# A change to a kernel

A Trainium2 kernel in Tile. Each change is traced through the code before it is run; then its result is given, and at the end why.

## The inputs

From the reference program:

~~~python
kernel_name = 'mk_sandwich_d1_jaxref_r8_55a8c5'
~~~

The reference program's inputs, by name, type and shape:

~~~text
L0_attn_x: float32 [4, 1024, 256]
L0_attn_W_qkv: float32 [8192, 256]
L0_attn_W_z: float32 [4096, 256]
L0_attn_W_b: float32 [32, 256]
L0_attn_W_a: float32 [32, 256]
L0_attn_W_out: float32 [256, 4096]
L0_attn_conv_w: float32 [8192, 4]
L0_attn_dt_bias: float32 [32]
L0_attn_A_log: float32 [32]
L0_attn_norm_w: float32 [128]
L0_ffn_lut: float32 [16]
L0_ffn_gate_idx: int32 [688, 256]
L0_ffn_up_idx: int32 [688, 256]
L0_ffn_down_idx: int32 [256, 688]
~~~

## The kernel

This version passes the check below. Parts that the changes do not touch are left out, as marked.

~~~python
from contextlib import ExitStack
from heapq import heapify, heappop, heappush
from itertools import chain
import concourse.bass as bass
import concourse.tile as tile
from concourse import mybir
from concourse._compat import with_exitstack
F32 = mybir.dt.float32
I32 = mybir.dt.int32
AF = mybir.ActivationFunctionType
ALU = mybir.AluOpType
P = 128
B, S, HID = 4, 1024, 256
NK, NV, D = 16, 32, 128
KCONV = 4
H = KCONV - 1
KEY, VAL = NK * D, NV * D
NT = B * S
NTILE = NT // P
KC = HID // P
HG = 4
NG = NV // HG
MG = HG // 2
C = 64
NPAIR = B // 2
NCH = S // C
BT = 2 * C
SB = 8
NSB = NTILE // SB
BS = 32
INTER, NLUT = 688, 16
LN_EPS, RMS_EPS, NRM2_MIN = 1e-5, 1e-6, 1e-24
LOG1P_SERIES = 1 / 64
BIG = 1e30
PIECE = 344
END = object()
OUT_LAG = 5
COMPUTE = {
# ... lines 39 to 43 left out
I_TILES = [(i, min(P, INTER - i)) for i in range(0, INTER, P)]
def bc(ap, shape):
    return ap.to_broadcast(shape)
@with_exitstack
# ... lines 48 to 64 left out
):
    nc = tc.nc
    V, A, G_, T_ = nc.vector, nc.scalar, nc.gpsimd, nc.tensor
    const = ctx.enter_context(tc.tile_pool(name="const", bufs=1))
    big = ctx.enter_context(tc.tile_pool(name="big", bufs=1))
    dram = ctx.enter_context(tc.tile_pool(name="dram", bufs=1, space=bass.MemoryType.DRAM))
    psum = ctx.enter_context(tc.tile_pool(name="psum", bufs=4, space=bass.MemoryType.PSUM))
    psum2 = ctx.enter_context(tc.tile_pool(name="psum2", bufs=2, space=bass.MemoryType.PSUM))
    def bank(name):
        return psum.tile([P, 512], F32, tag="ps", name=name)
    def two_banks(name):
        return psum2.tile([P, 2, 512], F32, tag="pp", name=name)
    def filled(name, val, cols=P):
        t = const.tile([P, cols], F32, name=name)
        G_.memset(t, val)
        return t
    def select(t, base, mult, pattern, op=ALU.is_ge):
        G_.affine_select(
            out=t, in_=t, compare_op=op, fill=0.0, base=base, pattern=pattern, channel_multiplier=mult
        )
    ones = filled("ones", 1.0, BS)
    ident = filled("ident", 1.0)
    select(ident, 0, 1, [[-1, P]], ALU.is_equal)
    triu = filled("triu", 1.0)
    select(triu, 0, -1, [[1, P]])
    G_.memset(triu[0:C, C:P], 0.0)
    slow = filled("slow", 1.0)
    select(slow, -1, 1, [[-1, P]])
    G_.memset(slow[C:P, 0:C], 0.0)
    triuc = const.tile([P, C], F32, name="triuc")
    for ab in range(2):
        half = slice(ab * C, (ab + 1) * C)
        G_.tensor_copy(triuc[half, :], triu[half, half])
    rsqrt = filled("rsqrt", -0.5, 1)
    above = const.tile([P, C], F32, name="above")
    G_.tensor_scalar(above, triuc, -1.0, BIG, ALU.add, ALU.mult)
    cw = const.tile([P, (2 * KEY + VAL) // P, KCONV], F32, name="cw")
    nc.sync.dma_start(cw, convw)
    nw = const.tile([P, 1], F32, name="nw")
    nc.sync.dma_start(nw, normw)
    lutb = const.tile([P, NLUT], F32, name="lutb")
    nc.sync.dma_start(lutb, lut.to_broadcast([P, NLUT]))
    xnT = big.tile([P, KC, B, H + S], F32, name="xnT")
    G_.memset(xnT[:, :, :, 0:H], 0.0)
    def by_rows(ps, rhs, ti):
        n, p = divmod(ti, NPAIR)
        for kc in range(KC):
            for ab in range(2):
                T_.matmul(
                    ps[ab * C : (ab + 1) * C, :],
                    lhsT=xnT[:, kc, 2 * p + ab, H + n * C : H + (n + 1) * C],
                    rhs=rhs(kc),
                    start=kc == 0,
                    stop=kc == KC - 1,
                )
    wgu_d = dram.tile([2, HID, INTER], F32, name="wgu_d")
    wd_d = dram.tile([INTER, HID], F32, name="wd_d")
    acc_d = dram.tile([NTILE, P, HID], F32, name="acc_d")
    DK = 6 * NTILE * HG
    dk_d = dram.tile([NG, P, DK], F32, name="dk_d")
    rows_d = dram.tile([NG, 2, NTILE * HG, C], F32, name="rows_d")
    def rows_of(t, n0, n, p, ab):
        r = (2 * p + ab) * S + n0 * C
        return t[r : r + n * C, :].rearrange("(n t) d -> t n d", t=C)
    def tile_rows(xt, p, ab):
        return xt.rearrange("q (n p) d -> q n p d", p=NPAIR)[ab * C : (ab + 1) * C, :, p, :]
    def layer_norm_stats(pool, src, n, tag):
        mv = pool.tile([P, n, 2], F32, tag=f"mv{tag}", name=f"mv{tag}")
        for i in range(n):
            st = pool.tile([P, 6], F32, tag=f"st{tag}", name=f"st{tag}")
            V.bn_stats(st, src(i))
            V.bn_aggr(mv[:, i, :], st)
        r = pool.tile([P, n], F32, tag=f"r{tag}", name=f"r{tag}")
        G_.tensor_scalar_add(r, mv[:, :, 1], LN_EPS)
        G_.tensor_tensor(r, r, bc(rsqrt, [P, n]), ALU.pow)
        return mv, r
    def normed_to(dst, src, mv, r, i):
        V.tensor_scalar(dst, src, mv[:, i, 0:1], r[:, i : i + 1], ALU.subtract, ALU.mult)
    def transposed(dst, srcs):
        for kc in range(KC):
            pt = bank("pt")
            for i, src in enumerate(srcs):
                T_.transpose(pt[:, i * P : (i + 1) * P], src[:, kc * P : (kc + 1) * P], ident)
            to = dst(kc)
            A.copy(to, pt if len(to.shape) == 2 else pt.rearrange("p (n b t) -> p n b t", n=2, b=B))
    with tc.tile_pool(name="pre", bufs=2) as pre, tc.tile_pool(name="gates", bufs=1) as gp:
        wb = gp.tile([P, KC, 2 * NV], F32, name="wb")
        nc.sync.dma_start(wb, wba.rearrange("(c p) n -> p c n", p=P))
        dtr = gp.tile([P, NV], F32, name="dtr")
        nc.sync.dma_start(dtr, dtb.to_broadcast([P, NV]))
        nea = gp.tile([P, NV], F32, name="nea")
        nc.sync.dma_start(nea, alog.to_broadcast([P, NV]))
        ba = gp.tile([P, NTILE, 2 * NV], F32, name="ba")
        sel = []
        for ab in range(2):
            rows = gp.tile([P, P], F32, name=f"sel{ab}")
            G_.memset(rows, 0.0)
            G_.memset(rows[ab * C : (ab + 1) * C, :], 1.0)
            sel.append(rows)
        for s in range(NSB):
            xt = pre.tile([P, SB, HID], F32, name="xt")
            for p in range(NPAIR):
                for ab in range(2):
                    nc.sync.dma_start(tile_rows(xt, p, ab), rows_of(x, 4 * s, 4, p, ab))
            mv, r = layer_norm_stats(pre, lambda i: xt[:, i, :], SB, "a")
            for i in range(SB):
                normed_to(xt[:, i, :], xt[:, i, :], mv, r, i)
            for h in range(2):
                at = H + (4 * s + 2 * h) * C
                transposed(
                    lambda kc: xnT[:, kc, :, at : at + BT].rearrange("p b (n t) -> p n b t", n=2),
                    [xt[:, 4 * h + i, :] for i in range(4)],
                )
            pg = bank("pg")
            for i in range(SB):
                by_rows(pg[:, i * 64 : (i + 1) * 64], lambda kc: wb[:, kc, :], s * SB + i)
            A.copy(ba[:, s * SB : (s + 1) * SB, :], pg.rearrange("p (t n) -> p t n", n=64))
        full = [P, NTILE, NV]
        gl = gp.tile(full, F32, name="gl")
        beta = gp.tile(full, F32, name="beta")
        A.activation(beta, ba[:, :, 0:NV], AF.Sigmoid)
        A.activation(nea, nea, AF.Exp)
        V.tensor_scalar_mul(nea, nea, -1.0)
        y = gp.tile(full, F32, name="y")
        u = gp.tile(full, F32, name="u")
        w = gp.tile(full, F32, name="w")
        d = gp.tile(full, F32, name="d")
        l = gp.tile(full, F32, name="l")
        V.tensor_tensor(y, ba[:, :, NV:], bc(dtr.unsqueeze(1), full), ALU.add)
        A.activation(u, y, AF.Abs)
        A.activation(u, u, AF.Exp, scale=-1.0)
        V.tensor_scalar_add(w, u, 1.0)
        A.activation(l, w, AF.Ln)
        V.tensor_scalar(d, w, -1.0, LOG1P_SERIES / 2, ALU.add, ALU.max)
        V.reciprocal(d, d)
        V.tensor_mul(l, l, d)
        V.tensor_mul(l, l, u)
        V.tensor_scalar(w, u, -1 / 4, 1 / 3, ALU.mult, ALU.add)
        V.tensor_mul(w, w, u)
        V.scalar_tensor_tensor(w, w, -1 / 2, u, ALU.add, ALU.mult)
        V.scalar_tensor_tensor(w, w, 1.0, u, ALU.add, ALU.mult)
        V.tensor_sub(l, l, w)
        V.scalar_tensor_tensor(l, u, LOG1P_SERIES, l, ALU.is_gt, ALU.mult)
        V.tensor_add(l, l, w)
        V.tensor_scalar_max(y, y, 0.0)
        V.tensor_add(y, y, l)
        V.tensor_tensor(gl, y, bc(nea.unsqueeze(1), full), ALU.mult)
        nth = NTILE * HG
        for g in range(NG):
            hs = slice(g * HG, (g + 1) * HG)
            dk = pre.tile([P, DK], F32, tag="dk", name="dk")
            ps = bank("pgate")
            for i, lhs in enumerate((triu, slow)):
                T_.matmul(ps[:, i * nth : (i + 1) * nth], lhsT=lhs, rhs=gl[:, :, hs], start=True, stop=True)
            A.activation(dk[:, 0 : 2 * nth], ps[:, 0 : 2 * nth], AF.Exp)
            V.tensor_copy(dk[:, 2 * nth : 3 * nth], ps[:, 0:nth])
            ps = bank("pgate")
            for ab in range(2):
                T_.matmul(
                    ps[:, ab * nth : (ab + 1) * nth], lhsT=sel[ab], rhs=gl[:, :, hs], start=True, stop=True
                )
            el = dk[:, 4 * nth : 6 * nth].rearrange("p (t a h) -> p a t h", a=2, h=HG)
            A.activation(el, ps[:, 0 : 2 * nth].rearrange("p (a t h) -> p a t h", a=2, h=HG), AF.Exp)
            V.tensor_copy(dk[:, 3 * nth : 4 * nth].rearrange("p (t h) -> p t h", h=HG), beta[:, :, hs])
            ps = bank("prow")
            T_.transpose(ps[:, :P], dk[:, 2 * nth : 3 * nth], ident)
            rows = pre.tile([P, P], F32, tag="rows", name="rows")
            A.copy(rows, ps[:, :P])
            for ab in range(2):
                nc.sync.dma_start(rows_d[g, ab], rows[:, ab * C : (ab + 1) * C])
            nc.sync.dma_start(dk_d[g], dk)
    def lut_pieces(pool):
        jobs = []
        for n, idx in ((0, gidx), (1, uidx)):
            for r in range(KC):
                for h in range(INTER // PIECE):
                    rows, cols = slice(r * P, (r + 1) * P), slice(h * PIECE, (h + 1) * PIECE)
                    jobs.append((idx[rows, cols], wgu_d[n, rows, cols], P, PIECE))
        for r, n in I_TILES:
            jobs.append((didx[r : r + n, :], wd_d[r : r + n, :], n, HID))
        for src, dst, n, cols in jobs:
            ix = pool.tile([P, PIECE], I32, tag="lx", name="lx")
            w = pool.tile([P, PIECE], F32, tag="lw", name="lw")
            nc.sync.dma_start(ix[:n, :cols], src)
            for e in range(NLUT):
                t = pool.tile([P, PIECE], F32, tag="lt", name="lt") if e else None
                o = t if e else w
                G_.tensor_scalar(
                    o[:n, :cols], ix[:n, :cols], float(e), lutb[:n, e : e + 1], ALU.is_equal, ALU.mult
                )
                if e:
                    G_.tensor_add(w[:n, :cols], w[:n, :cols], t[:n, :cols])
                yield
            nc.sync.dma_start(dst, w[:n, :cols])
    with ExitStack() as main:
        w1 = main.enter_context(tc.tile_pool(name="w1", bufs=1))
        w2 = main.enter_context(tc.tile_pool(name="w2", bufs=2))
        sc = main.enter_context(tc.tile_pool(name="sc", bufs=1))
        sd = main.enter_context(tc.tile_pool(name="sd", bufs=5, space=bass.MemoryType.DRAM))
        pieces = lut_pieces(sc)
        def t4(name, bufs=1):
            return sc.tile([P, HG, P], F32, tag=name, name=name, bufs=bufs)
        h4 = [P, HG, P]
        def as4(ps):
            return ps.rearrange("p (h i) -> p h i", h=HG)
        NZ = 3
        zeroed = {}
        for name in ("ue", "ae"):
            zeroed[name] = [w1.tile(h4, F32, tag=f"{name}{i}", name=name) for i in range(NZ)]
            for t in zeroed[name]:
                G_.memset(t, 0.0)
        NQ = SB * HG * 2 // 4
        pads = [w1.tile([P, NQ, P], F32, tag=f"pad{i}", name="pad") for i in range(2)]
        for t in pads:
            G_.memset(t, 0.0)
        states = [w1.tile([P, 2, HG, P], F32, tag=f"S{p}", name="S") for p in range(NPAIR)]
        wsrc = wqkv.rearrange("(c p) (n i) -> p c n i", p=P, i=P)
        w_qk, w_v, w_z, w_o, dks = {}, {}, {}, {}, {}
        def load_qk(g):
            wq = w1.tile([P, KC, 2 * MG, P], F32, tag="wq", name="wq")
            for j, at in enumerate((MG * g, NK + MG * g)):
                for kc in range(KC):
                    nc.sync.dma_start(wq[:, kc, MG * j : MG * (j + 1), :], wsrc[:, kc, at : at + MG, :])
            w_qk[g] = wq
            dk = w2.tile([P, DK], F32, tag="dkm", name="dkm")
            nc.sync.dma_start(dk, dk_d[g])
            nth = NTILE * HG
            views = [dk[:, i * nth : (i + 1) * nth].rearrange("p (t h) -> p t h", h=HG) for i in range(4)]
            views.append(dk[:, 4 * nth :].rearrange("p (t a h) -> p t a h", a=2, h=HG))
            dks[g] = views
        def load_v(g):
            wv = w1.tile([P, KC, HG, P], F32, tag="wv", name="wv")
            at = 2 * NK + HG * g
            for kc in range(KC):
                nc.sync.dma_start(wv[:, kc, :, :], wsrc[:, kc, at : at + HG, :])
            w_v[g] = wv
        def load_z(g):
            rows = slice(g * HG * P, (g + 1) * HG * P)
            wzs = w1.tile([P, KC, HG * P], F32, tag="wzs", name="wzs")
            nc.sync.dma_start(wzs, wz[:, rows].rearrange("(c p) n -> p c n", p=P))
            w_z[g] = wzs
        def load_o(g):
            rows = slice(g * HG * P, (g + 1) * HG * P)
            wo = w1.tile([P, HG, HID], F32, tag="wo", name="wo")
            nc.sync.dma_start(wo, wout[rows, :].rearrange("(h p) n -> p h n", p=P))
            G_.tensor_scalar_mul(wo, wo, nw)
            w_o[g] = wo
        class Super:
            def __init__(self, n):
                self.g, self.s = divmod(n, NSB)
                self.t0 = self.s * SB
                self.first = self.s == 0
                self.last = self.s == NSB - 1
                self.qk, self.qku, self.vt, self.cores, self.rr, self.exp = {}, {}, {}, {}, {}, {}
        supers = [Super(n) for n in range(NG * NSB)]
        def channel(k, blk, n, far):
            last = k.last and blk == 1
            if n < 2 * MG:
                m, j = divmod(n, 2)
                if n == 0:
                    k.qk[blk] = [
                        w1.tile([P, 2, NPAIR, 2, 2, C], F32, tag=f"qk{i}", name=f"qk{i}", bufs=2)
                        for i in range(MG)
                    ]
                    if blk == 0:
                        k.qkd = sd.tile([SB, P, MG, 2, 2 * C], F32, tag="qkd", name="qkd")
                    if k.g not in w_qk:
                        load_qk(k.g)
                wt = w_qk[k.g][:, :, MG * j + m, :]
                ch = (NK if j else 0) + MG * k.g + m
                dst = k.qk[blk][m][:, :, :, 1 - j, :, :]
            else:
                h = n - 2 * MG
                if h == 0:
                    k.vt[blk] = [
                        w1.tile([P, 512], F32, tag="vt", name="vt", bufs=2 * HG) for _ in range(HG)
                    ]
                    if k.g not in w_v:
                        load_v(k.g)
                wt = w_v[k.g][:, :, h, :]
                ch = 2 * NK + HG * k.g + h
                dst = k.vt[blk][h].rearrange("p (n q a t) -> p n q a t", n=2, q=NPAIR, a=2)
            ps = two_banks("pp").rearrange("p q (a t) -> p (q a) t", a=2)
            c0 = (k.t0 // NPAIR + 2 * blk) * C
            for p in range(NPAIR):
                for kc in range(KC):
                    T_.matmul(
                        ps[:, 2 * p : 2 * p + 2, : H + BT],
                        lhsT=wt[:, kc, :],
                        rhs=xnT[:, kc, 2 * p : 2 * p + 2, c0 : c0 + H + BT],
                        start=kc == 0,
                        stop=kc == KC - 1,
                    )
            if last and k.g + 1 < NG:
                if n == 2 * MG - 1:
                    load_qk(k.g + 1)
                if n == 2 * MG + HG - 1:
                    load_v(k.g + 1)
            cv = sc.tile([P, B, BT], F32, tag="cv", name="cv", bufs=3)
            A.activation(cv, ps[:, :, H : H + BT], AF.Copy, scale=cw[:, ch, H : H + 1])
            yield far
            for i in reversed(range(H)):
                V.scalar_tensor_tensor(cv, ps[:, :, i : i + BT], cw[:, ch, i : i + 1], cv, ALU.mult, ALU.add)
                if i == H - 1:
                    yield 1
            yield 2
            A.activation(dst, cv.rearrange("p (q a) (n t) -> p n q a t", a=2, n=2), AF.Silu)
            if n < 2 * MG:
                nc.sync.dma_start(
                    k.qkd[4 * blk : 4 * blk + 4, :, m, 1 - j, :].rearrange("u p t -> p u t"),
                    dst.rearrange("p n q a t -> p (n q) (a t)"),
                )
        def norms(k, blk):
            if blk == 0:
                k.n2 = w2.tile([P, SB, MG, 2], F32, tag="n2", name="n2", bufs=5)
                k.cc = w2.tile([P, SB, HG], F32, tag="cc", name="cc", bufs=5)
                k.ncd = w2.tile([P, SB, HG], F32, tag="ncd", name="ncd", bufs=5)
                k.ms = w2.tile([P, SB, HG], F32, tag="ms", name="ms", bufs=5)
                k.ltd = sd.tile([P, SB, HG, C], F32, tag="ltd", name="ltd")
                k.atd = sd.tile([P, SB, HG, C], F32, tag="atd", name="atd")
                k.vd, k.vtd = (sd.tile([P, BS, BS], F32, tag=f"vd{i}", name="vd") for i in range(2))
                k.nd = sd.tile([P, NQ, BS], F32, tag="nd", name="nd")
            us = slice(4 * blk, 4 * blk + 4)
            squares = []
            for m in range(MG):
                for j in range(2):
                    src = k.qk[blk][m][:, :, :, j, :, :].rearrange("p n q a t -> p (n q) (a t)")
                    sq = sc.tile([P, 4, P], F32, tag="sq", name="sq", bufs=4)
                    A.activation(sq, src, AF.Square)
                    squares.append(sq)
                yield
            ps = bank("pn")
            for q, sq in enumerate(squares):
                T_.matmul(
                    ps[q * BS : (q + 1) * BS, :],
                    lhsT=ones,
                    rhs=sq.rearrange("p i t -> p (i t)"),
                    start=True,
                    stop=True,
                )
            nT = sc.tile([P, 4, P], F32, tag="sq", name="nT", bufs=4)
# ... lines 406 to 416 left out
            rk = w2.tile([P, 4, MG], F32, tag="rk", name="rk")
# ... lines 418 to 428 left out
        def roots(k):
            k.nnk = w2.tile([P, SB, MG], F32, tag="nnk", name="nnk", bufs=5)
            A.activation(k.nnk, k.n2[:, :, :, 0], AF.Sqrt)
            A.mul(k.nnk, k.nnk, -1.0)
            yield
        def scores(k, blk):
# ... lines 435 to 437 left out
            for u0 in us:
                th = (k.t0 + u0) * HG
                dc = sc.tile(sh, F32, tag="dc", name="dc", bufs=2)
# ... lines 441 to 457 left out
            for n, (u0, dc) in enumerate(zip(us, dcs)):
# ... lines 459 to 473 left out
                for name, j, dst in (("lT", 0, k.ltd), ("aT", 1, k.atd)):
                    o = sc.tile(sh, F32, tag=name, name=name)
# ... lines 476 to 482 left out
        def invert(k):
            lb = sc.tile([P, BS, BS], F32, tag="lb", name="lb")
# ... lines 485 to 488 left out
            v = sc.tile([P, BS, BS], F32, tag="v", name="v")
            G_.memset(v, 0.0)
            G_.memset(v.rearrange("p c i -> p (c i)")[:, :: BS + 1], 1.0)
            yield
            for j in range(BS - 1):
                w = BS - 1 - j
                sh = [P, j + 1, w]
                t = sc.tile([P, BS * BS // 4], F32, tag="rank1", name="rank1", bufs=2)
                t = t[:, : (j + 1) * w].rearrange("p (c i) -> p c i", i=w)
                V.tensor_tensor(t, bc(v[:, 0 : j + 1, j : j + 1], sh), bc(lb[:, j : j + 1, j + 1 :], sh), ALU.mult)
                V.tensor_tensor(v[:, 0 : j + 1, j + 1 :], v[:, 0 : j + 1, j + 1 :], t, ALU.subtract)
                if j < BS - 2:
                    yield
            nc.sync.dma_start(k.vd, v)
            k.lb, k.v = lb, v
        def build(k):
            pad1, pad2 = pads
            mt = sc.tile([P, NQ, BS], F32, tag="mt", name="mt")
# ... lines 507 to 532 left out
            m1 = sc.tile([P, NQ, BS], F32, tag="m1", name="m1")
# ... lines 534 to 546 left out
            nb = sc.tile([P, NQ, BS], F32, tag="mt", name="nb")
            A.activation(nb, ps.rearrange("p (w i) -> p w i", i=BS), AF.Copy, scale=-1.0)
            nc.sync.dma_start(k.nd, nb)
        def expand(k, u):
            at = (supers.index(k) * SB + u) % NZ
            ue, ae = (zeroed[name][at] for name in ("ue", "ae"))
            for q in range(4):
                rows = slice(q * BS, (q + 1) * BS)
                src = k.vd[q * BS + u * HG : q * BS + (u + 1) * HG, :, :]
                nc.sync.dma_start(ue[rows, :, rows], src.rearrange("h c i -> c h i"))
            for ab in range(2):
                a0 = ab * C
                lo, hi = slice(a0, a0 + BS), slice(a0 + BS, a0 + C)
                hb, w = divmod(u * HG, NQ)
                q = slice((2 * ab + hb) * BS, (2 * ab + hb + 1) * BS)
                nc.sync.dma_start(ue[lo, :, hi], k.nd[q, w : w + HG, :])
                half = slice(a0, a0 + C)
                nc.sync.dma_start(ae[half, :, half], k.atd[half, u, :, :])
            k.exp[u] = ue, ae
            qku = sc.tile([P, MG, 2, 2, C], F32, tag="qku", name="qku", bufs=2)
            nc.sync.dma_start(qku.rearrange("p m j a t -> p m j (a t)"), k.qkd[u])
            k.qku[u] = qku
        def step(k, u):
# ... lines 570 to 575 left out
            S_ = states[p]
# ... lines 577 to 606 left out
            ue, ae = k.exp.pop(u)
            def applied(w, src, name):
                ps = bank(name)
                for h in range(HG):
                    T_.matmul(as4(ps)[:, h, :], lhsT=w[:, h, :], rhs=src[:, h, :], start=True, stop=True)
                return ps
# ... lines 613 to 615 left out
            if not last:
# ... lines 617 to 621 left out
                kt = sc.tile([P, MG, P], F32, tag="kt", name="kt")
# ... lines 623 to 636 left out
            junk = sc.tile([P, P], F32, tag="junk", name="junk")
# ... lines 638 to 654 left out
        def rms(k, blk):
            us = slice(4 * blk, 4 * blk + 4)
            rr = w2.tile([P, 4, HG], F32, tag="rr", name="rr", bufs=3)
            eq = w2.tile([P, 4, MG], F32, tag="eq", name="eq")
# ... lines 659 to 672 left out
        def project_out(k, u):
# ... lines 674 to 676 left out
            ac = sc.tile([P, HID], F32, tag="ac", name="ac", bufs=3)
# ... lines 678 to 706 left out
            if end:
                load_o(k.g + 1)
        def drain(*gens):
            for gen in gens:
                for _ in gen:
                    pass
        place, due, count = 0, [], 0
        def resume(gen):
            nonlocal count
            wait = next(gen, None)
            if wait:
                heappush(due, (place + wait, count, gen))
                count += 1
        def go(gen):
            nonlocal place
            late = [entry for entry in due if entry[2] is gen]
            while late:
                due.remove(late[0])
                heapify(due)
                resume(gen)
                late = [entry for entry in due if entry[2] is gen]
            if gen is not None:
                resume(gen)
            place += 1
            while due and due[0][0] <= place:
                resume(heappop(due)[2])
        load_qk(0)
        load_v(0)
        load_z(0)
        load_o(0)
        older, gated, started = None, None, {}
        def work(kind, n, *args):
            if not 0 <= n < len(supers):
                return None
            key = (kind, n, *args)
            if key not in started:
                started[key] = kind(supers[n], *args)
            return started[key]
        LQ = 2 * SB + 5
        LV = SB // 2
        SLOTS = [
# ... lines 748 to 756 left out
        NU = NTILE // 4
        row2 = [P, 2, HID]
        def raw(tag, bufs, shape=h4):
            return w1_or_sc[tag].tile(shape, F32, tag=tag, name=tag, bufs=bufs)
# ... lines 761 to 777 left out
        def weights_ffn():
            ffn["wgu"] = [
                t.rearrange("p w i -> p (w i)")[:, : KC * INTER].rearrange("p (c i) -> p c i", c=KC) for t in pads
            ]
            for n in range(2):
                nc.sync.dma_start(ffn["wgu"][n], wgu_d[n].rearrange("(c p) i -> p c i", p=P))
        def last_ffn():
            flat = lambda t: t.rearrange("p " + " ".join("abcde"[: len(t.shape) - 1]) + " -> p (" + " ".join("abcde"[: len(t.shape) - 1]) + ")")
            hs = [raw("vt", 2 * HG, [P, 512]) for _ in range(2 * HG)] + [flat(raw("cv", 3, [P, B, BT])) for _ in range(3)]
            ffn["h"] = hs + [flat(raw("x0", 1))]
            ffn["y"] = [flat(raw("core", OUT_LAG)).rearrange("p (i d) -> p i d", d=HID) for _ in range(4)]
        def rows2(name, v, ring):
            pair = [ffn[name][(2 * v + i) % (2 * ring)] for i in range(2)]
            return pair, [pair[i // 2][:, i % 2, :] for i in range(4)]
        def chunk_rows(t, n, ab):
            return t.rearrange("(p b t) d -> b t p d", p=NPAIR, b=2)[ab, n * C : (n + 1) * C]
        def fetch(v):
            xt, _ = rows2("x", v, 4)
            acb, _ = rows2("a", v, 2)
            for i in range(2):
                for ab in range(2):
                    nc.sync.dma_start(xt[i][ab * C : (ab + 1) * C], chunk_rows(x, 2 * v + i, ab))
                at = 4 * v + 2 * i
                nc.sync.dma_start(acb[i], acc_d[at : at + 2].rearrange("t p d -> p t d"))
        def prepared(v):
# ... lines 803 to 808 left out
            for i in range(4):
                normed_to(acb[i], acb[i], mv, r, i)
                G_.tensor_add(xt[i], xt[i], acb[i])
            yield
            mv, r = layer_norm_stats(w2, lambda i: xt[i], 4, "c")
            yield
            for i in range(4):
                normed_to(acb[i], xt[i], mv, r, i)
            yield
            at = H + v * BT
            for kc in range(KC):
                pt = bank("pt")
# ... lines 821 to 841 left out
        def down(v, i):
            _, y = rows2("y", v, 2)
            py = bank("py")
            for n, (_, k) in enumerate(I_TILES):
                T_.matmul(
                    py[:, :HID],
                    lhsT=ffn["h"][v % 2 * len(I_TILES) + n][:k, i * P : (i + 1) * P],
                    rhs=ffn["wd"][n // 4][:k, n % 4, :],
                    start=n == 0,
                    stop=n == len(I_TILES) - 1,
                )
            A.copy(y[i], py[:, :HID])
        def ended(v, tiles):
            _, y = rows2("y", v, 2)
            xp, xt = rows2("x", v, 4)
            mv, r = layer_norm_stats(w2, lambda i: y[tiles[i]], len(tiles), f"d{len(tiles)}")
            yield
            for n, i in enumerate(tiles):
                normed_to(y[i], y[i], mv, r, n)
                G_.tensor_add(xt[i], xt[i], y[i])
                if i % 2:
                    for ab in range(2):
                        nc.sync.dma_start(chunk_rows(out, 2 * v + i // 2, ab), xp[i // 2][ab * C : (ab + 1) * C])
            yield
        def early_ffn():
            begin_ffn()
            gens = [prepared(v) for v in range(2)]
            for gen in gens:
                next(gen)
            yield
            for gen in gens:
                while next(gen, END) is not END:
                    yield
            gens = [prepared(v) for v in range(2, 4)]
            weights_ffn()
            for gen in gens:
                next(gen)
            yield
            for two in range(5):
                for gen in gens:
                    next(gen, None)
                yield
        EARLY = len(supers) * SB - 16
        early = early_ffn()
        units = [(k, u) for k in supers for u in range(SB)]
        with tc.manual_schedule(engines=COMPUTE):
            for s in range(-LQ, len(units)):
                n, i = divmod(s, SB)
                nq, iq = divmod(s + LQ, SB)
                nv, iv = divmod(s + LV, SB)
                gens = {}
                newer = step(*units[s]) if s >= 0 else None
                for c in "01234":
                    gens["N" + c], gens["O" + c] = newer, older
                gens["J"] = older
                gens["T"] = gens["U"] = gated
                gated = project_out(*units[s - OUT_LAG]) if s >= OUT_LAG else None
                gens["Z"] = gated
                if 0 <= nv < len(supers):
                    gens["A"] = channel(supers[nv], iv // 4, 2 * MG + iv % 4, 2)
                if nq < len(supers):
                    gens["B"] = channel(supers[nq], iq // 4, iq % 4, 1)
                inv = work(invert, nq - 1 if iq >= 4 else nq - 2)
                made = work(build, nq - 2)
                root = [work(rms, *divmod(s // 4 - 1, 2))] + ([work(roots, n + 1)] if i == 4 else [])
                ahead = units[s + 1] if 0 <= s + 1 < len(units) else None
                if ahead and ahead[1]:
                    expand(*ahead)
                for name in SLOTS[iq].split():
# ... lines 911 to 922 left out
                    elif c == "s":
                        gen = work(scores, *divmod(block, 2))
                    elif c == "b":
                        gen = made
                    else:
                        gen = gens.get(name)
                    go(gen)
                    if name == "O4":
                        next(pieces, None)
                        if ahead and not ahead[1]:
                            expand(*ahead)
                if inv and iq == 2:
                    drain(inv)
                older = newer
                if s >= EARLY:
                    next(early, None)
            drain(older)
            drain(rms(supers[-1], 1))
            drain(*(gen for _, _, gen in sorted(due)))
            drain(early)
            last_ffn()
            rest = [gated] + [project_out(*unit) for unit in units[len(units) - OUT_LAG :]]
# ... lines 945 to 983 left out
):
# ... lines 985 to 1005 left out
    for name, v in ins.items():
        v = np.ascontiguousarray(v)
        arrays[f"in_{name}"] = v
        args.append(
            nc.dram_tensor(f"in_{name}", v.shape, mybir.dt.from_np(v.dtype), kind="ExternalInput").ap()
        )
    args.append(nc.dram_tensor("out_y", (NT, HID), F32, kind="ExternalOutput").ap())
# ... lines 1013 to 1017 left out
~~~

## The check

Each version is built for the chip and then run in the instruction-level simulator with its race detector on. The run must end, and the outputs must be finite and agree with the reference within bounds. A version can fail by a data race, a semaphore race, a deadlock, NaN or inf, wrong values, a read of memory that it has not written, or a refusal by the build. The simulator fills memory that was never written with NaN and refuses most reads of bytes that still belong to an earlier tile. Tile gives a tile its slot at its first write; tiles of one tag take their slots in the order in which the code first writes them, while other ready work may be reordered; a deadlock over slots is found when the kernel is built.

## Change 1, to the kernel above

~~~diff
--- before.py
+++ after.py
@@ -82,7 +82,7 @@
         G_.affine_select(
             out=t, in_=t, compare_op=op, fill=0.0, base=base, pattern=pattern, channel_multiplier=mult
         )
-    ones = filled("ones", 1.0, BS)
+    ones = filled("ones", 1.0)
     ident = filled("ident", 1.0)
     select(ident, 0, 1, [[-1, P]], ALU.is_equal)
     triu = filled("triu", 1.0)
@@ -99,11 +99,8 @@
     above = const.tile([P, C], F32, name="above")
     G_.tensor_scalar(above, triuc, -1.0, BIG, ALU.add, ALU.mult)
     cw = const.tile([P, (2 * KEY + VAL) // P, KCONV], F32, name="cw")
-    nc.sync.dma_start(cw, convw)
     nw = const.tile([P, 1], F32, name="nw")
-    nc.sync.dma_start(nw, normw)
     lutb = const.tile([P, NLUT], F32, name="lutb")
-    nc.sync.dma_start(lutb, lut.to_broadcast([P, NLUT]))
     xnT = big.tile([P, KC, B, H + S], F32, name="xnT")
     G_.memset(xnT[:, :, :, 0:H], 0.0)
     def by_rows(ps, rhs, ti):
@@ -121,13 +118,7 @@
     wd_d = dram.tile([INTER, HID], F32, name="wd_d")
     acc_d = dram.tile([NTILE, P, HID], F32, name="acc_d")
     DK = 6 * NTILE * HG
-    dk_d = dram.tile([NG, P, DK], F32, name="dk_d")
     rows_d = dram.tile([NG, 2, NTILE * HG, C], F32, name="rows_d")
-    def rows_of(t, n0, n, p, ab):
-        r = (2 * p + ab) * S + n0 * C
-        return t[r : r + n * C, :].rearrange("(n t) d -> t n d", t=C)
-    def tile_rows(xt, p, ab):
-        return xt.rearrange("q (n p) d -> q n p d", p=NPAIR)[ab * C : (ab + 1) * C, :, p, :]
     def layer_norm_stats(pool, src, n, tag):
         mv = pool.tile([P, n, 2], F32, tag=f"mv{tag}", name=f"mv{tag}")
         for i in range(n):
@@ -140,99 +131,6 @@
         return mv, r
     def normed_to(dst, src, mv, r, i):
         V.tensor_scalar(dst, src, mv[:, i, 0:1], r[:, i : i + 1], ALU.subtract, ALU.mult)
-    def transposed(dst, srcs):
-        for kc in range(KC):
-            pt = bank("pt")
-            for i, src in enumerate(srcs):
-                T_.transpose(pt[:, i * P : (i + 1) * P], src[:, kc * P : (kc + 1) * P], ident)
-            to = dst(kc)
-            A.copy(to, pt if len(to.shape) == 2 else pt.rearrange("p (n b t) -> p n b t", n=2, b=B))
-    with tc.tile_pool(name="pre", bufs=2) as pre, tc.tile_pool(name="gates", bufs=1) as gp:
-        wb = gp.tile([P, KC, 2 * NV], F32, name="wb")
-        nc.sync.dma_start(wb, wba.rearrange("(c p) n -> p c n", p=P))
-        dtr = gp.tile([P, NV], F32, name="dtr")
-        nc.sync.dma_start(dtr, dtb.to_broadcast([P, NV]))
-        nea = gp.tile([P, NV], F32, name="nea")
-        nc.sync.dma_start(nea, alog.to_broadcast([P, NV]))
-        ba = gp.tile([P, NTILE, 2 * NV], F32, name="ba")
-        sel = []
-        for ab in range(2):
-            rows = gp.tile([P, P], F32, name=f"sel{ab}")
-            G_.memset(rows, 0.0)
-            G_.memset(rows[ab * C : (ab + 1) * C, :], 1.0)
-            sel.append(rows)
-        for s in range(NSB):
-            xt = pre.tile([P, SB, HID], F32, name="xt")
-            for p in range(NPAIR):
-                for ab in range(2):
-                    nc.sync.dma_start(tile_rows(xt, p, ab), rows_of(x, 4 * s, 4, p, ab))
-            mv, r = layer_norm_stats(pre, lambda i: xt[:, i, :], SB, "a")
-            for i in range(SB):
-                normed_to(xt[:, i, :], xt[:, i, :], mv, r, i)
-            for h in range(2):
-                at = H + (4 * s + 2 * h) * C
-                transposed(
-                    lambda kc: xnT[:, kc, :, at : at + BT].rearrange("p b (n t) -> p n b t", n=2),
-                    [xt[:, 4 * h + i, :] for i in range(4)],
-                )
-            pg = bank("pg")
-            for i in range(SB):
-                by_rows(pg[:, i * 64 : (i + 1) * 64], lambda kc: wb[:, kc, :], s * SB + i)
-            A.copy(ba[:, s * SB : (s + 1) * SB, :], pg.rearrange("p (t n) -> p t n", n=64))
-        full = [P, NTILE, NV]
-        gl = gp.tile(full, F32, name="gl")
-        beta = gp.tile(full, F32, name="beta")
-        A.activation(beta, ba[:, :, 0:NV], AF.Sigmoid)
-        A.activation(nea, nea, AF.Exp)
-        V.tensor_scalar_mul(nea, nea, -1.0)
-        y = gp.tile(full, F32, name="y")
-        u = gp.tile(full, F32, name="u")
-        w = gp.tile(full, F32, name="w")
-        d = gp.tile(full, F32, name="d")
-        l = gp.tile(full, F32, name="l")
-        V.tensor_tensor(y, ba[:, :, NV:], bc(dtr.unsqueeze(1), full), ALU.add)
-        A.activation(u, y, AF.Abs)
-        A.activation(u, u, AF.Exp, scale=-1.0)
-        V.tensor_scalar_add(w, u, 1.0)
-        A.activation(l, w, AF.Ln)
-        V.tensor_scalar(d, w, -1.0, LOG1P_SERIES / 2, ALU.add, ALU.max)
-        V.reciprocal(d, d)
-        V.tensor_mul(l, l, d)
-        V.tensor_mul(l, l, u)
-        V.tensor_scalar(w, u, -1 / 4, 1 / 3, ALU.mult, ALU.add)
-        V.tensor_mul(w, w, u)
-        V.scalar_tensor_tensor(w, w, -1 / 2, u, ALU.add, ALU.mult)
-        V.scalar_tensor_tensor(w, w, 1.0, u, ALU.add, ALU.mult)
-        V.tensor_sub(l, l, w)
-        V.scalar_tensor_tensor(l, u, LOG1P_SERIES, l, ALU.is_gt, ALU.mult)
-        V.tensor_add(l, l, w)
-        V.tensor_scalar_max(y, y, 0.0)
-        V.tensor_add(y, y, l)
-        V.tensor_tensor(gl, y, bc(nea.unsqueeze(1), full), ALU.mult)
-        nth = NTILE * HG
-        for g in range(NG):
-            hs = slice(g * HG, (g + 1) * HG)
-            dk = pre.tile([P, DK], F32, tag="dk", name="dk")
-            ps = bank("pgate")
-            for i, lhs in enumerate((triu, slow)):
-                T_.matmul(ps[:, i * nth : (i + 1) * nth], lhsT=lhs, rhs=gl[:, :, hs], start=True, stop=True)
-            A.activation(dk[:, 0 : 2 * nth], ps[:, 0 : 2 * nth], AF.Exp)
-            V.tensor_copy(dk[:, 2 * nth : 3 * nth], ps[:, 0:nth])
-            ps = bank("pgate")
-            for ab in range(2):
-                T_.matmul(
-                    ps[:, ab * nth : (ab + 1) * nth], lhsT=sel[ab], rhs=gl[:, :, hs], start=True, stop=True
-                )
-            el = dk[:, 4 * nth : 6 * nth].rearrange("p (t a h) -> p a t h", a=2, h=HG)
-            A.activation(el, ps[:, 0 : 2 * nth].rearrange("p (a t h) -> p a t h", a=2, h=HG), AF.Exp)
-            V.tensor_copy(dk[:, 3 * nth : 4 * nth].rearrange("p (t h) -> p t h", h=HG), beta[:, :, hs])
-            ps = bank("prow")
-            T_.transpose(ps[:, :P], dk[:, 2 * nth : 3 * nth], ident)
-            rows = pre.tile([P, P], F32, tag="rows", name="rows")
-            A.copy(rows, ps[:, :P])
-            for ab in range(2):
-                nc.sync.dma_start(rows_d[g, ab], rows[:, ab * C : (ab + 1) * C])
-            nc.sync.dma_start(dk_d[g], dk)
     def lut_pieces(pool):
         jobs = []
         for n, idx in ((0, gidx), (1, uidx)):
@@ -271,12 +169,8 @@
         zeroed = {}
         for name in ("ue", "ae"):
             zeroed[name] = [w1.tile(h4, F32, tag=f"{name}{i}", name=name) for i in range(NZ)]
-            for t in zeroed[name]:
-                G_.memset(t, 0.0)
         NQ = SB * HG * 2 // 4
         pads = [w1.tile([P, NQ, P], F32, tag=f"pad{i}", name="pad") for i in range(2)]
-        for t in pads:
-            G_.memset(t, 0.0)
         states = [w1.tile([P, 2, HG, P], F32, tag=f"S{p}", name="S") for p in range(NPAIR)]
         wsrc = wqkv.rearrange("(c p) (n i) -> p c n i", p=P, i=P)
         w_qk, w_v, w_z, w_o, dks = {}, {}, {}, {}, {}
@@ -286,12 +180,6 @@
                 for kc in range(KC):
                     nc.sync.dma_start(wq[:, kc, MG * j : MG * (j + 1), :], wsrc[:, kc, at : at + MG, :])
             w_qk[g] = wq
-            dk = w2.tile([P, DK], F32, tag="dkm", name="dkm")
-            nc.sync.dma_start(dk, dk_d[g])
-            nth = NTILE * HG
-            views = [dk[:, i * nth : (i + 1) * nth].rearrange("p (t h) -> p t h", h=HG) for i in range(4)]
-            views.append(dk[:, 4 * nth :].rearrange("p (t a h) -> p t a h", a=2, h=HG))
-            dks[g] = views
         def load_v(g):
             wv = w1.tile([P, KC, HG, P], F32, tag="wv", name="wv")
             at = 2 * NK + HG * g
@@ -309,6 +197,107 @@
             nc.sync.dma_start(wo, wout[rows, :].rearrange("(h p) n -> p h n", p=P))
             G_.tensor_scalar_mul(wo, wo, nw)
             w_o[g] = wo
+        wb = sc.tile([P, MG, P], F32, tag="kt", name="wb")[:, :KC, : 2 * NV]
+        dtr = w1.tile([P, NV], F32, name="dtr")
+        nea = w1.tile([P, NV], F32, name="nea")
+        ba = w1.tile([P, NTILE, 2 * NV], F32, name="ba")
+        def chunk_rows(t, n, ab):
+            return t.rearrange("(p b t) d -> b t p d", p=NPAIR, b=2)[ab, n * C : (n + 1) * C]
+        def first_norm(v):
+            xt = []
+            for n in range(2):
+                t = t4("core", OUT_LAG).rearrange("p h i -> p (h i)").rearrange("p (i d) -> p i d", d=HID)
+                for ab in range(2):
+                    nc.sync.dma_start(t[ab * C : (ab + 1) * C], chunk_rows(x, 2 * v + n, ab))
+                xt += [t[:, i, :] for i in range(2)]
+            yield
+            mv, r = layer_norm_stats(w2, lambda i: xt[i], 4, "b")
+            for i in range(4):
+                normed_to(xt[i], xt[i], mv, r, i)
+            yield
+            at = H + v * BT
+            for kc in range(KC):
+                pt = bank("pt")
+                for i in range(4):
+                    T_.transpose(pt[:, i * P : (i + 1) * P], xt[i][:, kc * P : (kc + 1) * P], ident)
+                A.copy(
+                    xnT[:, kc, :, at : at + BT].rearrange("p b (n t) -> p n b t", n=2),
+                    pt.rearrange("p (n b t) -> p n b t", n=2, b=B),
+                )
+            pg = bank("pg")
+            for i in range(4):
+                by_rows(pg[:, i * 2 * NV : (i + 1) * 2 * NV], lambda kc: wb[:, kc, :], 4 * v + i)
+            A.copy(ba[:, 4 * v : 4 * v + 4, :], pg[:, : 8 * NV].rearrange("p (t n) -> p t n", t=4))
+            yield
+        def gates(g, t0, t1):
+            nth = NTILE * HG
+            if t0 == 0:
+                dk = w2.tile([P, DK], F32, tag="dkm", name="dkm")
+                views = [dk[:, i * nth : (i + 1) * nth].rearrange("p (t h) -> p t h", h=HG) for i in range(4)]
+                views.append(dk[:, 4 * nth :].rearrange("p (t a h) -> p t a h", a=2, h=HG))
+                dks[g] = views
+                dk_of[g] = dk
+            dk = dk_of[g]
+            n = (t1 - t0) * HG
+            hs = slice(g * HG, (g + 1) * HG)
+            sh = [P, t1 - t0, HG]
+            def th(t):
+                return t.rearrange("p (t h) -> p t h", h=HG)
+            y, u, w, beta = (dk[:, i * nth + t0 * HG : i * nth + t1 * HG] for i in range(4))
+            last = dk[:, 4 * nth + 2 * t0 * HG : 4 * nth + 2 * t1 * HG]
+            d, l = last[:, :n], last[:, n:]
+            V.tensor_tensor(th(y), ba[:, t0:t1, NV + g * HG : NV + (g + 1) * HG], bc(dtr[:, hs].unsqueeze(1), sh), ALU.add)
+            yield
+            A.activation(u, y, AF.Abs)
+            A.activation(u, u, AF.Exp, scale=-1.0)
+            A.activation(th(beta), ba[:, t0:t1, hs], AF.Exp, scale=-1.0)
+            if g == 0 and t0 == 0:
+                A.activation(nea, nea, AF.Exp)
+            yield
+            V.tensor_scalar_add(w, u, 1.0)
+            V.tensor_scalar_add(beta, beta, 1.0)
+            V.reciprocal(beta, beta)
+            if g == 0 and t0 == 0:
+                V.tensor_scalar_mul(nea, nea, -1.0)
+            yield
+            A.activation(l, w, AF.Ln)
+            yield
+            V.tensor_scalar(d, w, -1.0, LOG1P_SERIES / 2, ALU.add, ALU.max)
+            V.reciprocal(d, d)
+            V.tensor_mul(l, l, d)
+            V.tensor_mul(l, l, u)
+            V.tensor_scalar(w, u, -1 / 4, 1 / 3, ALU.mult, ALU.add)
+            V.tensor_mul(w, w, u)
+            yield
+            V.scalar_tensor_tensor(w, w, -1 / 2, u, ALU.add, ALU.mult)
+            V.scalar_tensor_tensor(w, w, 1.0, u, ALU.add, ALU.mult)
+            V.tensor_sub(l, l, w)
+            V.scalar_tensor_tensor(l, u, LOG1P_SERIES, l, ALU.is_gt, ALU.mult)
+            V.tensor_add(l, l, w)
+            V.scalar_tensor_tensor(l, y, 0.0, l, ALU.max, ALU.add)
+            V.tensor_tensor(th(l), th(l), bc(nea[:, hs].unsqueeze(1), sh), ALU.mult)
+            yield
+            ps = bank("pgate")
+            for i, lhs in enumerate((triu, slow)):
+                T_.matmul(ps[:, i * n : (i + 1) * n], lhsT=lhs, rhs=l, start=True, stop=True)
+            sums = [bank("pgate")[:, :n] for _ in range(2)]
+            for ab, to in enumerate(sums):
+                half = slice(ab * C, (ab + 1) * C)
+                T_.matmul(to, lhsT=ones[half, :], rhs=l[half], start=True, stop=True)
+            two = dk[:, 0 : 2 * nth].rearrange("p (s x) -> p s x", s=2)[:, :, t0 * HG : t1 * HG]
+            A.activation(two, ps[:, : 2 * n].rearrange("p (s x) -> p s x", s=2), AF.Exp)
+            for ab, to in enumerate(sums):
+                A.activation(last.rearrange("p (t a h) -> p t a h", a=2, h=HG)[:, :, ab, :], th(to), AF.Exp)
+            V.tensor_copy(w, ps[:, 0:n])
+            yield
+            ps = bank("prow")
+            T_.transpose(ps[:n, :P], w, ident)
+            rows = sc.tile([P, P], F32, tag="rows", name="rows")
+            A.copy(rows[:n], ps[:n, :P])
+            for ab in range(2):
+                nc.sync.dma_start(rows_d[g, ab, t0 * HG : t1 * HG], rows[:n, ab * C : (ab + 1) * C])
+            yield
+        dk_of = {}
         class Super:
             def __init__(self, n):
                 self.g, self.s = divmod(n, NSB)
@@ -362,11 +351,17 @@
                     load_v(k.g + 1)
             cv = sc.tile([P, B, BT], F32, tag="cv", name="cv", bufs=3)
             A.activation(cv, ps[:, :, H : H + BT], AF.Copy, scale=cw[:, ch, H : H + 1])
-            yield far
-            for i in reversed(range(H)):
-                V.scalar_tensor_tensor(cv, ps[:, :, i : i + BT], cw[:, ch, i : i + 1], cv, ALU.mult, ALU.add)
-                if i == H - 1:
-                    yield 1
+            if far:
+                yield far
+                for i in reversed(range(H)):
+                    V.scalar_tensor_tensor(cv, ps[:, :, i : i + BT], cw[:, ch, i : i + 1], cv, ALU.mult, ALU.add)
+                    if i == H - 1:
+                        yield 1
+            else:
+                for i in reversed(range(H)):
+                    t = w1.tile([P, 512], F32, tag="vt", name="tap", bufs=2 * HG).rearrange("p (b t) -> p b t", b=B)
+                    A.activation(t, ps[:, :, i : i + BT], AF.Copy, scale=cw[:, ch, i : i + 1])
+                    G_.tensor_add(cv, cv, t)
             yield 2
             A.activation(dst, cv.rearrange("p (q a) (n t) -> p n q a t", a=2, n=2), AF.Silu)
             if n < 2 * MG:
@@ -397,7 +392,7 @@
             for q, sq in enumerate(squares):
                 T_.matmul(
                     ps[q * BS : (q + 1) * BS, :],
-                    lhsT=ones,
+                    lhsT=ones[:, :BS],
                     rhs=sq.rearrange("p i t -> p (i t)"),
                     start=True,
                     stop=True,
@@ -493,7 +488,7 @@
             for j in range(BS - 1):
                 w = BS - 1 - j
                 sh = [P, j + 1, w]
-                t = sc.tile([P, BS * BS // 4], F32, tag="rank1", name="rank1", bufs=2)
+                t = sc.tile([P, BS * BS // 4], F32, tag="rank1", name="rank1")
                 t = t[:, : (j + 1) * w].rearrange("p (c i) -> p c i", i=w)
                 V.tensor_tensor(t, bc(v[:, 0 : j + 1, j : j + 1], sh), bc(lb[:, j : j + 1, j + 1 :], sh), ALU.mult)
                 V.tensor_tensor(v[:, 0 : j + 1, j + 1 :], v[:, 0 : j + 1, j + 1 :], t, ALU.subtract)
@@ -730,10 +725,33 @@
             place += 1
             while due and due[0][0] <= place:
                 resume(heappop(due)[2])
-        load_qk(0)
-        load_v(0)
-        load_z(0)
-        load_o(0)
+        SLOTS_G = NSB * SB
+        coming = {}
+        def ahead_gates(s):
+            g = s // SLOTS_G + 1
+            if g < NG:
+                if g not in coming:
+                    coming[g] = gates(g, 0, NTILE)
+                next(coming[g])
+        norms_1 = [first_norm(v) for v in range(NTILE // 4)]
+        gates_0 = [gates(0, 0, SB), gates(0, SB, NTILE)]
+        def started_up(s):
+            v = s + LQ + 1
+            if v < len(norms_1):
+                drain(norms_1[v])
+                if v + 2 < len(norms_1):
+                    next(norms_1[v + 2])
+            for n, at in enumerate((0, len(norms_1))):
+                if s + LQ == at:
+                    for _ in range(4):
+                        next(gates_0[n])
+                if s + LQ == at + 1:
+                    drain(gates_0[n])
+            if v + 1 < len(norms_1):
+                next(norms_1[v + 1])
+            if v == 2:
+                for t in (*zeroed["ue"], *zeroed["ae"], *pads):
+                    G_.memset(t, 0.0)
         older, gated, started = None, None, {}
         def work(kind, n, *args):
             if not 0 <= n < len(supers):
@@ -789,8 +807,6 @@
         def rows2(name, v, ring):
             pair = [ffn[name][(2 * v + i) % (2 * ring)] for i in range(2)]
             return pair, [pair[i // 2][:, i % 2, :] for i in range(4)]
-        def chunk_rows(t, n, ab):
-            return t.rearrange("(p b t) d -> b t p d", p=NPAIR, b=2)[ab, n * C : (n + 1) * C]
         def fetch(v):
             xt, _ = rows2("x", v, 4)
             acb, _ = rows2("a", v, 2)
@@ -810,7 +826,7 @@
                 normed_to(acb[i], acb[i], mv, r, i)
                 G_.tensor_add(xt[i], xt[i], acb[i])
             yield
-            mv, r = layer_norm_stats(w2, lambda i: xt[i], 4, "c")
+            mv, r = layer_norm_stats(w2, lambda i: xt[i], 4, "b")
             yield
             for i in range(4):
                 normed_to(acb[i], xt[i], mv, r, i)
@@ -854,7 +870,7 @@
         def ended(v, tiles):
             _, y = rows2("y", v, 2)
             xp, xt = rows2("x", v, 4)
-            mv, r = layer_norm_stats(w2, lambda i: y[tiles[i]], len(tiles), f"d{len(tiles)}")
+            mv, r = layer_norm_stats(w2, lambda i: y[tiles[i]], len(tiles), "b" if len(tiles) == 4 else "d")
             yield
             for n, i in enumerate(tiles):
                 normed_to(y[i], y[i], mv, r, n)
@@ -885,6 +901,21 @@
         early = early_ffn()
         units = [(k, u) for k in supers for u in range(SB)]
         with tc.manual_schedule(engines=COMPUTE):
+            next(norms_1[0])
+            nc.sync.dma_start(wb, wba.rearrange("(c p) n -> p c n", p=P))
+            load_qk(0)
+            next(norms_1[1])
+            nc.sync.dma_start(dtr, dtb.to_broadcast([P, NV]))
+            nc.sync.dma_start(nea, alog.to_broadcast([P, NV]))
+            nc.sync.dma_start(cw, convw)
+            nc.sync.dma_start(nw, normw)
+            nc.sync.dma_start(lutb, lut.to_broadcast([P, NLUT]))
+            load_v(0)
+            load_z(0)
+            load_o(0)
+            drain(norms_1[0])
+            next(norms_1[2])
+            next(norms_1[1])
             for s in range(-LQ, len(units)):
                 n, i = divmod(s, SB)
                 nq, iq = divmod(s + LQ, SB)
@@ -900,7 +931,7 @@
                 if 0 <= nv < len(supers):
                     gens["A"] = channel(supers[nv], iv // 4, 2 * MG + iv % 4, 2)
                 if nq < len(supers):
-                    gens["B"] = channel(supers[nq], iq // 4, iq % 4, 1)
+                    gens["B"] = channel(supers[nq], iq // 4, iq % 4, 0 if s < -LV and iq % 2 else 1)
                 inv = work(invert, nq - 1 if iq >= 4 else nq - 2)
                 made = work(build, nq - 2)
                 root = [work(rms, *divmod(s // 4 - 1, 2))] + ([work(roots, n + 1)] if i == 4 else [])
@@ -927,13 +958,20 @@
                     else:
                         gen = gens.get(name)
                     go(gen)
+                    if name == "s" and s >= 0 and s % SLOTS_G in (4, 8, 12):
+                        ahead_gates(s)
                     if name == "O4":
-                        next(pieces, None)
+                        if s >= 0:
+                            next(pieces, None)
                         if ahead and not ahead[1]:
                             expand(*ahead)
                 if inv and iq == 2:
                     drain(inv)
                 older = newer
+                if s < 0:
+                    started_up(s)
+                elif s % SLOTS_G in (3, 5, 9, 10, 13):
+                    ahead_gates(s)
                 if s >= EARLY:
                     next(early, None)
             drain(older)
~~~

### Trace

1. Hunks in order.
- `ones` grows to [128,128]; `norms` takes `ones[:, :BS]`.
- The loads of `cw`, `nw`, `lutb` move under `manual_schedule`.
- `dk_d`, `rows_of`, `tile_rows`, `transposed`, pools `pre`, `gates` and the prologue go.
- The memsets of `zeroed` and `pads` move to `started_up`.
- `load_qk` loses the `dkm` load.
- New: `wb` (tag `kt`), `dtr`, `nea`, `ba` in `w1`, `first_norm` (tag `core`), `gates` (tags `dkm`, `rows`, three `ps` banks).
- `channel` gains `far == 0` with `tap` tiles on tag `vt`.
- `rank1` goes from 2 slots to 1.
- New schedulers `ahead_gates`, `started_up`.
- Stat tags "c" and "d4" become "b".
- `pieces` advances only for s >= 0.

2. Left out in part: begin_ffn, build, gate_up, invert, kernel, norms, prepared, project_out, rms, scores, step, and `SLOTS`; nothing is assumed of them.

3. `first_norm`, tag `core`, 5 slots. LQ = 21, so v = s + 22, and there are 8 generators. Preamble: loads for v=0 (tiles 1, 2) and v=1 (3, 4). `drain(norms_1[0])` issues the last reads of tiles 1 and 2, then v=2 loads tiles 5 and 6; tile 6 waits for tile 1, whose transposes are already issued. At s=-21: drain v=1, load v=3 (7, 8, into slots of tiles 2 and 3, readers issued), normalise v=2. At s=-16: drain 6, no load since 8 < 8 is false, normalise 7. At s=-15: drain 7. Every generator gets load, normalise, transpose in that order, with at most five tiles awaiting readers.

4. Does `xnT` get written before `channel` reads it? Super nq, block blk reads columns c0 = (4·nq + 2·blk)·64 up to c0 + 131, which needs v = 2·nq + blk and the three columns before. Block (0,0) runs at s=-21 with v=0 drained in the preamble. Block (0,1) runs at s=-17, v=1 drained at s=-21. Super 1 starts at s=-13, after all eight are drained. Columns 0:3 keep their memset. `by_rows(..., 4*v+i)` gives n = 2v + i//2, p = i%2, matching `xt` order (chunk, pair) and the `p n b t` copy with b = 2p + ab.

5. `wb` is [128,2,128] sliced to [:, :2, :64], shape-equal to `kt` (MG = 2). Its load precedes `drain(norms_1[0])`. Its last read is at s=-15, and `step` first runs at s=0, so the single slot frees in time.

6. `ba` against `gates_0`. `gates(0,0,8)` starts at s=-21 after `drain(norms_1[1])`, so tiles 0:8 are written. `gates(0,8,32)` starts at s + 21 = 8, s=-13, after v=7 at s=-15. `nea` gets Exp in the second and the −1 in the third `next` of the first generator, before its use in the sixth. `dtr` and `nea` are loaded in the preamble.

7. Aliasing in `dk`. nth = 128. y, u, w, beta sit in regions 0 to 3. For t0=0, n=32: `last` = 512:576, d = 512:544, l = 544:576. For t0=8, n=96: `last` = 576:768. The halves are disjoint, and the (t a h) view at 4·nth + 8·t0 matches `views[4]`. y's last read is `scalar_tensor_tensor(l, y, 0.0, ...)` and u's the `is_gt` line, both before `two` overwrites regions 0 and 1. All four matmuls reading l are issued before the activations that overwrite `last`, so Tile's write-after-read edges hold. w then receives `ps[:, 0:n]`, the unexponentiated sum, as before.

8. Values. beta = 1/(1 + exp(−x)) is the sigmoid; exp overflows only below about −88, implausible for projections of normalised rows. `max(y,0) + l` then × `nea` equals the old `gl`. `ones[half, :]` with `l[half]` sums 64 partitions into all 128 outputs, as `sel[ab]` did. Both operands start at partition 0 or 64, matching row tiles. The Trainium skill, "PSUM — Partial Sum Buffer", warns that two row tiles writing one bank collide; `sums` gives each its own bank. Three `ps` tiles are live from four slots, and all readers are issued before the `yield`. ScalarE reads `ps` for `two` and VectorE for `w`; both are Tile-tracked accesses to one tile.

9. Are later groups' gates finished in time? `gates` has 8 yields. Per 32 slots `ahead_gates` fires after the slot at 3, 5, 9, 10, 13 and at "s" names at 4, 8, 12. With one "s" per such slot that is 8 calls, ending with the `rows_d` store at s%32 = 13 and no StopIteration. With LQ = 21, s = 4, 8, 12 give iq = 1, 5, 1. The count of "s" names there is unseen. Group g+1's q/k channels begin at s%32 = 11 (block 0 through 14); its final `dk` contents come at the seventh call, s%32 = 12. The matmuls of `norms` for block 0 need all four channels, so they come at 14 or later, after both 12 and 13.

10. The same test for group 0. Super 0: gates drained at s=-20, block 0 channels end at s=-18. Super 1: gates drained at s=-12, its block 0 channels run s=-13 to −10. Both readers come later.

11. `dkm` slots, 2. The dk for g+1 is first written at s%32 = 3 of group g, needing the slot of g−1. Its steps ended at the group's start, with `older` finishing at slot 0 or 1. Readers that lag by OUT_LAG = 5 or `rms` of the previous block could be later than slot 3. The passing code loaded it at nq = last super, iq = 7, s%32 = 10. The first writer is now a VectorE instruction in manual order; a later VectorE read of the old dk would deadlock. `rms` and `project_out` have no printed use of `dks`, so this stays open.

12. `tap` on `vt`, 8 slots. far = 0 only for s < −4, when no A channel has run (nv ≥ 0 from s = −4). Each tap is written by ScalarE from PSUM and read by `G_.tensor_add` on SBUF, which is legal. The first yield is 2, truthy, so `resume` queues it. PSUM `ps` is then read by ScalarE alone.

13. `rank1` with one slot: multiply and subtract are both issued before each `yield`, so the next tile waits only on an issued reader. Memsets at v == 2, s=-20, precede the first `expand` (s=-1) and `build` (nq−2 ≥ 0, s ≥ −5). `pieces` needs 14·16 + 1 = 225 calls (8 + 6 jobs); EARLY = 240, so s = 0..239 gives 240, and `weights_ffn` comes later still. Tag "b" has two slots in `w2`; `early_ffn` runs two `prepared` at a time, draining the first pair in turn, with the second pair interleaved. A second "b" tile there needs the first's slot: after both take their first, generator 2's `normed_to` reads are issued before its new tile, which frees that slot.

14. SBUF. `ba` adds 8192 B permanently, `dtr`/`nea` 256, `ones` 384, `rows` 512; `rank1` returns 1024, and stat tags a little. Net is about 8 KiB; the main total cannot be formed from the printed lines. The slot trimming shows the budget is tight.

15. Weighing. No printed line gives a certain fault. Open risks, in order: SBUF space at build, a slot cycle on `dkm` or "b", the unseen "s" count. The riskiest new access is overwriting `last` while l feeds the matmuls, closed by all four `T_.matmul` lines standing before the `A.activation` lines. The forecast is a pass.

Verdict before the run: it passes the check (chance of passing: 62 in 100).

### Result

The version passed the check. It also gave the right result on a Trainium2 chip.

## Why change 1 passed

A near version failed with a data race:

~~~text
PsumBankConflict: PSUM bank conflict (core 0): PE WRITE(pgate_384) and the earlier PE WRITE(pgate_384) both use PSUM bank 2, partitions 0-31, and nothing orders them: the earlier instruction is PE instruction #83 and engine PE is only synchronized with PE instructions through #64. PSUM collision: two Tensor Engine matmuls from different row tiles (stationary operands at SBUF partitions 0 and 64, tiling mode 64x128) write the same PSUM bank quadrant (partitions 0-127 and 0-127) without ordering. The PE array runs different row tiles of one tiling mode concurrently; on trn2 this is NRT error 1004 (PSUM_COLLISION) at 4 or more fp32 columns per matmul and silently wrong sums at 1-2 columns.
[cut]
~~~

From that version to this one:

~~~diff
--- before.py
+++ after.py
@@ -281,15 +281,12 @@
             for i, lhs in enumerate((triu, slow)):
                 T_.matmul(ps[:, i * n : (i + 1) * n], lhsT=lhs, rhs=l, start=True, stop=True)
-            ps2 = bank("pgate")
-            for ab in range(2):
+            sums = [bank("pgate")[:, :n] for _ in range(2)]
+            for ab, to in enumerate(sums):
                 half = slice(ab * C, (ab + 1) * C)
-                T_.matmul(ps2[:, ab * n : (ab + 1) * n], lhsT=ones[half, :], rhs=l[half], start=True, stop=True)
+                T_.matmul(to, lhsT=ones[half, :], rhs=l[half], start=True, stop=True)
             two = dk[:, 0 : 2 * nth].rearrange("p (s x) -> p s x", s=2)[:, :, t0 * HG : t1 * HG]
             A.activation(two, ps[:, : 2 * n].rearrange("p (s x) -> p s x", s=2), AF.Exp)
-            A.activation(
-                last.rearrange("p (t a h) -> p a t h", a=2, h=HG),
-                ps2[:, : 2 * n].rearrange("p (a t h) -> p a t h", a=2, h=HG),
-                AF.Exp,
-            )
+            for ab, to in enumerate(sums):
+                A.activation(last.rearrange("p (t a h) -> p t a h", a=2, h=HG)[:, :, ab, :], th(to), AF.Exp)
             V.tensor_copy(w, ps[:, 0:n])
             yield
~~~

The most fragile place is the pair of per-chunk sums in `gates`. The change replaces the full-height `sel[ab]` with `lhsT=ones[half, :]`, `rhs=l[half]`. Each matmul then contracts over 64 partitions, starting at 0 for ab=0 and at 64 for ab=1, so the two are different row tiles, and both write all 128 output partitions.

The rule is in the Trainium skill, "PSUM — Partial Sum Buffer": different row tiles must not write one bank at once, and trn2 raises error 1004 or gives silently wrong sums. The message agrees with it.

The near version wrote both into one tile, `ps2[:, ab * n : (ab + 1) * n]`. The columns were disjoint but the bank was shared. The message names two PE writes to `pgate_384`, bank 2, with stationary operands at partitions 0 and 64, which fits that loop.

`sums = [bank("pgate")[:, :n] for _ in range(2)]` takes two tiles that are live together, hence two banks. With `ps` that is three of the four slots.

The old prologue also put both sums in one bank. There `sel[ab]` was `[P, P]` starting at partition 0, so both matmuls used the same row tile. The `triu`/`slow` pair shares `ps` safely for that same reason.

The trace in hindsight. The forecast was right. Step 8 decided it, tying the row-tile rule to `sums` taking one bank per half. Step 15 ranked the overwrite of `last` as riskiest instead; the near version's failure lay in the bank sharing. 

The pass settles three doubts: SBUF space fits (step 14), no slot cycle forms on `dkm` or tag "b" (steps 11, 13), and `ahead_gates` finishes each group's gates in time (step 9). Steps 9, 10, 11 and 13 rested partly on left-out lines: `SLOTS`, `norms`, `rms`, `project_out`, `prepared`. Step 8's bound on the `Exp` input was a guess about the data.

To carry over. When a change turns a full-height masked matmul into matmuls on partition slices (`ones[half, :]` starting at 0 and 64) that write the same output partitions, check that the slices with different starts have their own PSUM banks, or that a wait or an explicit drain orders them; disjoint columns of one bank are not enough.
